# A change to a kernel

A Trainium2 kernel in raw Bass. Each change is traced through the code before it is run; then its result is given, and at the end why.

## The inputs

The reference program's inputs, by name, type and shape:

~~~text
x: float32 [6250, 256]
src: int32 [100000]
dst: int32 [100000]
edge_weight: float32 [100000]
L0_gnn_W0: float32 [256, 256]
L0_gnn_b0: float32 [256]
L0_gnn_g0: float32 [256]
L0_gnn_beta0: float32 [256]
L0_gnn_W1: float32 [256, 256]
L0_gnn_b1: float32 [256]
L0_gnn_g1: float32 [256]
L0_gnn_beta1: float32 [256]
L0_ffn_Wr: float32 [256, 8]
L0_ffn_br: float32 [8]
L0_ffn_ln_g: float32 [8, 256]
L0_ffn_ln_b: float32 [8, 256]
L0_ffn_W1: float32 [8, 256, 1024]
L0_ffn_b1: float32 [8, 1024]
L0_ffn_W2: float32 [8, 1024, 256]
L0_ffn_b2: float32 [8, 256]
L1_gnn_W_self: float32 [256, 256]
L1_gnn_b_self: float32 [256]
L1_gnn_W_msg: float32 [256, 256]
L1_gnn_b_msg: float32 [256]
L1_gnn_ln_gamma: float32 [256]
L1_gnn_ln_beta: float32 [256]
L1_ffn_attention_mask: float32 [8, 1, 1, 512]
L1_ffn_wr: float32 [256, 1]
L1_ffn_br: float32 [1]
L1_ffn_w1: float32 [256, 1024]
L1_ffn_b1: float32 [1024]
L1_ffn_w2: float32 [1024, 256]
L1_ffn_b2: float32 [256]
~~~

## The kernel

This version passes the check below. Parts that the changes do not touch are left out, as marked.

~~~python
from contextlib import ExitStack
import numpy as np
import concourse.bass as bass
from concourse import mybir
ALU = mybir.AluOpType
ACT = mybir.ActivationFunctionType
AX = mybir.AxisListType.X
F32 = mybir.dt.float32
BF16 = mybir.dt.bfloat16
F16 = mybir.dt.float16
U16 = mybir.dt.uint16
I32 = mybir.dt.int32
P = 128
N = 6250
D = 256
# ... lines 16 to 18 left out
NT = -(-N // P)
LAST = N - (NT - 1) * P
E = 100000
EC = 784
EROWS = E // EC
ETAIL = E - EROWS * EC
EU = 7
GROUPS = 4
SU = GROUPS * EU
HALF, QUARTERS = 4, 4
CH = EC
PLAN = HALF * QUARTERS
PIECES = -(-(E // P + NT) // (2 * PLAN)) * 2 * PLAN
QW = CH
# ... lines 33 to 40 stand in the diff
EVEN = EROWS // 16 * 16
KEYBITS = 13
# ... lines 43 to 45 left out
EX = 8
TOP = 2
FT = 256
MOE_TILES = (TOP * N + EX * (FT - 1)) // FT
KEEP = N // 2 - 1
MOD_TILES = -(-KEEP // FT)
MOD_COLS = MOD_TILES * FT // P
EPS = 1e-5
ROUNDS, WAYS = 4, 15
U = 7
# ... lines 56 to 63 stand in the diff
    def done(self, ins):
        ins.then_inc(self.sem, 1)
        self.n += 1
    def settle(self, but=0):
        self.eng.wait_ge(self.sem, self.base + self.n - but)
    def link(self, ins):
        self.done(ins)
        self.settle()
    def enter(self, i, per):
        self.start, self.per, self.base = self.n, per, i * per
    def leave(self, iterations):
        assert self.n - self.start == self.per, (self.n - self.start, self.per)
        self.n, self.base = self.start + iterations * self.per, 0
# ... lines 77 to 92 stand in the diff
    return dram[a * P:b * P, :].rearrange("(t p) d -> p t d", p=P)
class Program:
    def __init__(self, nc, ctx):
        self.nc, self.ctx, self.names, self.stage = nc, ctx, 0, ""
    def sb(self, name, shape, dt=F32, ctx=None):
        return (ctx or self.ctx).enter_context(self.nc.sbuf_tensor(self.stage + name, shape, dt))
    def ps(self, name, shape, ctx):
        return ctx.enter_context(self.nc.psum_tensor(self.stage + name, shape, F32))
    def sem(self, name, ctx):
        return self.nc.alloc_semaphore(self.stage + name)
def sort_edges_and_normalize(p, io, dram):
# ... lines 104 to 110 stand in the diff
        ones_row = p.plan[:, 0:MID // 2].bitcast(F16)
        pos = p.sb("pos", [P, EC], F32, ctx)
        pos_i = p.sb("pos_i", [P, EC], I32, ctx)
# ... lines 114 to 120 stand in the diff
        strip = p.sb("strip", [P, NT - 1 + TWICE], F16, ctx)
        chosen = p.sb("chosen", [TWICE, NT], F16, ctx)
# ... lines 123 to 125 left out
        fill = room[:, 0:2 * QW].bitcast(I32)
        zero = room[:, 2 * QW:2 * QW + 4 * D]
        wload = room[:, 2 * QW + 4 * D:2 * QW + 4 * D + 4 * KB * D].rearrange("p (k b d) -> p k b d", k=4, b=KB)
        xb = p.xb
        norm = RowNorm(p, ctx)
# ... lines 131 to 142 left out
        psw = [p.ps("psw", [P, 512], ctx), counted[:, 1, :]]
        s = lambda name: p.sem(name, ctx)
# ... lines 145 to 151 stand in the diff
            s("s_lane"), s("s_scaled"), s("s_hot"), s("s_placed"), s("s_whole"))
        s_seen, s_tools, s_mask, s_counted, s_full, s_excl, s_base, s_again, s_rank, s_pos = (
            s(n) for n in ("s_seen", "s_tools", "s_mask", "s_counted", "s_full", "s_excl", "s_base", "s_again", "s_rank",
                           "s_pos"))
        block = ctx.enter_context(nc.Block())
# ... lines 157 to 163 left out
        def _(pool):
# ... lines 165 to 179 left out
            nc.gpsimd.iota(p.part_no[:], [[0, 1]], base=0, channel_multiplier=1,
                           allow_small_or_imprecise_dtypes=True).then_inc(s_const, 1)
# ... lines 182 to 188 stand in the diff
                act.dma_start(wload[:, k, :, :], weights[k].rearrange("(b p) d -> p b d", p=P)).then_inc(s_wload, 16)
            for k in range(4):
# ... lines 191 to 196 left out
            with act.Fori(0, PLACED // U) as i:
                for j in range(U):
                    n = U * i + j
                    act.wait_ge(s_lane, n + 1)
                    for part, value in enumerate((edge_high, edge_low)):
                        nc.scalar.activation(hot[:, j, CH + part * P:CH + (part + 1) * P],
                                             hot[:, j, CH + 2 * P:CH + 3 * P], ACT.Copy,
                                             scale=value[:, bass.ds(n, 1)]).then_inc(s_scaled, 1)
            act.wait_ge(s_placed, U + PLACED + 2)
            nc.scalar.activation(p.edge_local[:, 0:CH].rearrange("p (b c) -> p b c", b=2),
                                 placed[0][:, :, 0:CH // 2], ACT.Copy, scale=float(LOW)).then_inc(s_whole, 1)
        @block.sync
        def _(sp):
            def load(out, source, sem):
                for a, b in ((0, EVEN), (EVEN, EROWS)):
                    sp.dma_start(out[a:b, :], source[a * EC:b * EC].rearrange("(p c) -> p c", c=EC)).then_inc(sem, 16)
                sp.dma_start(out[EROWS:EROWS + 1, 0:ETAIL],
                             source[EROWS * EC:E].rearrange("(a c) -> a c", a=1)).then_inc(sem, 16)
            sp.wait_ge(s_keyfill, 1)
            load(key[0], io["src"], s_keys0)
            sp.wait_ge(s_keyfill, 2)
            load(key[1], io["dst"], s_keys1)
            sp.wait_ge(s_keyfill, 3)
            load(weight, io["edge_weight"], s_keys1)
            sp.wait_ge(s_fill, 1)
            sp.dma_start(dram["table0"].rearrange("(p q) a -> p (q a)", p=P), fill[:, 0:QW]).then_inc(s_prefill, 16)
            sp.dma_start(dram["table1"].rearrange("(p q) a -> p (q a)", p=P), fill[:, :]).then_inc(s_prefill, 16)
            sp.wait_ge(s_xpad, 1)
            sp.dma_start(xb[:, 0:NT - 1, :], tiles(io["x"], 0, NT - 1)).then_inc(s_x, 16)
            sp.dma_start(xb[0:LAST, NT - 1, :], rows(io["x"], NT - 1, LAST)).then_inc(s_x, 16)
            sp.wait_ge(s_zero, 1)
            zeros = 0
            for name in ("moe_in", "moe_out"):
                flat = dram[name].rearrange("(g r) d -> g (r d)", r=4)
                total = flat.shape[0]
                first = 0 if name.endswith("in") else total - P // 4
                for g in range(first, total, P):
                    n = min(P, total - g)
                    sp.dma_start(flat[g:g + n, :], zero[0:n, :]).then_inc(s_zero, 16)
                    zeros += 1
            send_steps(sp, norm.made(), dram["xn"], xb, s_xnout)
            sp.wait_ge(s_xnout, 16 * STEPS)
# ... lines 239 to 246 left out
        def _(pe):
# ... lines 248 to 266 left out
            def rank(r):
                k, first, end, slots, order = runs[r]
                pe.wait_ge(s_base, k + 1)
                for t in range(NT):
# ... lines 271 to 274 left out
                    slot = slots[order[t % U]]
# ... lines 276 to 310 left out
        def _(dve):
            c = Chain(dve, s_dve)
            M = TWICE
            def count(k):
# ... lines 315 to 325 left out
                nc.vector.tensor_copy(full[0:M, :], running[0:M, EC - 1:EC]).then_inc(s_full, 1)
                dve.wait_ge(s_full, k + 1)
# ... lines 328 to 341 left out
            def rank(r):
                k, first, end, slots, order = runs[r]
# ... lines 344 to 351 left out
                with dve.Fori(0, STEPS) as i:
                    for u in range(U):
# ... lines 354 to 360 left out
                        nc.vector.copy_predicated(out, hit, slots[order[u]]).then_inc(s_pos, 1)
                dve.wait_ge(s_pos, 1 + NT * (r + 1))
            def places(part):
# ... lines 364 to 366 left out
            def address(k, part):
                nc.vector.scalar_tensor_tensor(out=addr[k][:, part], in0=lane[:, part], scalar=float(QW),
                                               in1=win_i[:, part], op0=ALU.mult, op1=ALU.add).then_inc(s_addr, 1)
            def tile_numbers(k):
# ... lines 371 to 374 left out
                c.link(nc.vector.tensor_copy(win[:], win_i[:]))
# ... lines 376 to 382 stand in the diff
            c.done(nc.vector.memset(p.ones[:], 1.0))
            c.done(nc.vector.memset(p.eps[:], EPS))
# ... lines 385 to 403 left out
            dve.wait_ge(s_keys0, 48)
# ... lines 405 to 411 stand in the diff
            address(0, part)
            rank(1)
            part = slice(SENT, EC)
# ... lines 415 to 417 left out
            c.link(nc.vector.tensor_single_scalar(pos_i[:, part], rec[0][:, part], LOWBITS, ALU.arith_shift_right))
            c.done(nc.vector.tensor_single_scalar(lane[:, part], rec[0][:, part], LOW - 1, ALU.bitwise_and))
            c.done(nc.vector.tensor_scalar(edge_high, pos_i[:, part], -float(NONE << (KEYBITS - LOWBITS)), None, ALU.add))
# ... lines 421 to 427 stand in the diff
            address(1, slice(0, EC))
            dve.wait_ge(s_const, 6)
            dve.wait_ge(s_x, 32)
            with dve.Fori(0, STEPS) as i:
                for u in range(U):
                    norm.take(flat(xb[:, bass.ds(U * i + u, 1), :]), U * i + u).then_inc(s_dve, 1)
# ... lines 434 to 452 left out
            dve.wait_ge(s_placed, U + PLACED + 1)
# ... lines 454 to 456 left out
            nc.vector.tensor_tensor(whole, whole, placed[1][:, :, 0:CH // 2], ALU.add).then_inc(s_whole, 1)
class RowNorm:
    def __init__(self, p, ctx):
        self.p = p
        tag = f"n{p.names}"
        p.names += 1
        self.stats = p.sb(tag + "stats", [P, NT, 6], F32, ctx)
        self.mean = p.sb(tag + "mean", [P, NT], F32, ctx)
        self.half = p.sb(tag + "half", [P, NT], F32, ctx)
        self.var = p.sb(tag + "var", [P, NT], F32, ctx)
        self.rstd = p.sb(tag + "rstd", [P, NT], F32, ctx)
        self.s_var = p.sem(tag + "s_var", ctx)
        self.s_std = p.sem(tag + "s_std", ctx)
        self.shift = p.sb(tag + "shift", [P, NT], F32, ctx)
        self.s_shift, self.s_by_dve, self.s_by_act = (p.sem(tag + x, ctx) for x in ("s_shift", "s_by_dve", "s_by_act"))
# ... lines 472 to 487 left out
    BY_DVE = 4
    def apply(self, dve, buf, out):
        v = self.p.nc.vector
        v.scalar_tensor_tensor(out=self.shift[:], in0=self.mean[:], scalar=-1.0, in1=self.rstd[:],
                               op0=ALU.mult, op1=ALU.mult).then_inc(self.s_shift, 1)
        with dve.Fori(0, STEPS) as i:
            for u in range(self.BY_DVE):
                t = bass.ds(U * i + u, 1)
                v.tensor_scalar(flat(out[:, t, :]), flat(buf[:, t, 0:D]), self.mean[:, t], self.rstd[:, t],
                                ALU.subtract, ALU.mult).then_inc(self.s_by_dve, 1)
    def apply_rest(self, act, buf, out):
        act.wait_ge(self.s_shift, 1)
        with act.Fori(0, STEPS) as i:
            for u in range(self.BY_DVE, U):
                t = bass.ds(U * i + u, 1)
                self.p.nc.scalar.activation(flat(out[:, t, :]), flat(buf[:, t, 0:D]), ACT.Identity,
                                            bias=self.shift[:, t], scale=self.rstd[:, t]).then_inc(self.s_by_act, 1)
# ... lines 505 to 509 left out
def flat(ap):
    return ap.rearrange("p a d -> p (a d)")
# ... lines 512 to 517 left out
class Binning:
    def __init__(self, p, ctx, bins, chunks):
# ... lines 520 to 572 left out
    def table(self, dve, c, k, row):
# ... lines 574 to 584 left out
def sum_over_edges(p, source, order, weighted, table, own=None):
    nc, v = p.nc, p.nc.vector
# ... lines 587 to 593 stand in the diff
        if weighted:
# ... lines 595 to 597 left out
        else:
# ... lines 599 to 614 stand in the diff
            s_put, s_flip, s_copied, s_own, s_taken, s_kept = (
# ... lines 616 to 618 left out
        if table is not None:
# ... lines 620 to 640 left out
            s_raw, s_dve, s_table, s_dense, s_ended, s_started, s_tiles, s_turned, s_kept_flip, s_low, s_high = (
# ... lines 642 to 646 left out
            parts = [(0, 512), (512, PIECES)]
            count_row = banks[1][0:1, PIECES - 512:PIECES - 512 + CH // EU]
        block = ctx.enter_context(nc.Block())
# ... lines 650 to 663 left out
        def _(sp):
            if table is not None:
                sp.dma_start(raw, table.rearrange("(p q) a -> p q a", p=P)).then_inc(s_raw, 16)
                sp.wait_ge(s_plan, 3)
            def step(i):
                _, used = nc.values_load_multi_w_load_instructions(
                    freed[:, bass.ds(GROUPS * i, GROUPS)], (mybir.EngineType.SP,), min_val=0, max_val=PIECES // HALF,
                    skip_runtime_bounds_check_because="the table counts groups of four pieces, from one up")
                for h in range(GROUPS):
                    if not (isinstance(i, int) and h < 2):
                        sp.wait_ge(s_sum, at_least_one(sp, used[h], PIECES // HALF))
                        sp.sem_inc(s_free, 1)
                    gate(sp, s_got[h], 16 * EU * i + 16 * EU, s_landed)
# ... lines 677 to 680 left out
        def _(act):
# ... lines 682 to 694 left out
            def step(i, owns):
                for h in range(GROUPS):
                    q = h // 2
                    if h % 2 == 0 and q < owns:
                        nc.scalar.activation(own_row[:, q, :], flat(p.xb[:, bass.ds(2 * i + q, 1), :]),
                                             ACT.Copy).then_inc(s_put, 1)
                    if q < owns:
                        if h % 2 == 0:
                            act.wait_ge(s_flip, 2 * i + q + 1)
                            nc.scalar.activation(own_flip[:, q, :], ps_flip[q][:, 0:D], ACT.Copy).then_inc(s_copied, 1)
                        else:
                            gate(act, s_own, 2 * i + q + 1, s_taken)
                            nc.scalar.activation(flat(p.xb[:, bass.ds(2 * i + q, 1), :]), ps_own[q][:, 0:D],
                                                 ACT.Copy).then_inc(s_kept, 1)
# ... lines 709 to 712 left out
        def _(pool):
            if not weighted:
# ... lines 715 to 734 stand in the diff
                pe.wait_ge(s_ended, 2)
                for half, (a, b) in enumerate(parts):
# ... lines 737 to 743 left out
                pe.wait_ge(s_dense, fields)
# ... lines 745 to 758 left out
                for b in range(BLOCKS):
                    first, end = BLOCK * b, BLOCK * b + reach[b]
# ... lines 761 to 772 left out
            pe.wait_ge(s_ready, 1)
            def step(i, owns):
                for k in range(PER):
# ... lines 776 to 783 left out
                    pe.wait_ge(s_landed, at_least_one(pe, need[k % QUARTERS], CH // EU))
                    pe.wait_ge(s_onehot, PER * i + k + 1)
# ... lines 786 to 809 left out
        def _(dve):
# ... lines 811 to 887 left out
            def build(k, c, built):
                out = onehot[:, k * HALF:(k + 1) * HALF, :]
                number = p.iota[:].unsqueeze(1).to_broadcast([P, HALF, P])
                local = p.edge_local[:, bass.ds(c, HALF)].unsqueeze(2).to_broadcast([P, HALF, P])
                ins = v.tensor_tensor(out, number, local, ALU.is_equal)
                if weighted:
                    ins.then_inc(s_built, 1)
                    dve.wait_ge(s_built, built)
                    weight = p.edge_weight[:, bass.ds(c, HALF)].unsqueeze(2).to_broadcast([P, HALF, P])
# ... lines 897 to 933 left out
class Project:
    def __init__(self, p, ctx, rhs, cols, put, take, then):
        self.p, self.rhs, self.cols, self.put, self.take, self.then = p, rhs, cols, put, take, then
        n = len(rhs)
        self.slots = p.sb("pr_rows", [P, U, n, D], F32, ctx)
        self.flip = p.sb("pr_flip", [P, U, n * D], F32, ctx)
        self.spare = p.sb("pr_spare", [P, 6], F32, ctx)
        self.ps_flip = [p.ps(f"pr_psflip{i}", [P, 512], ctx) for i in range(4)]
        self.ps_out = [p.ps(f"pr_psout{i}", [P, 512], ctx) for i in range(4)]
        self.s_put, self.s_flip, self.s_copied, self.s_out, self.s_taken = (
            p.sem(f"pr_{x}", ctx) for x in ("s_put", "s_flip", "s_copied", "s_out", "s_taken"))
# ... lines 945 to 1003 left out
    def act(self, act):
        nc, n = self.p.nc, len(self.rhs)
        for k in range(3):
            nc.scalar.activation(self.spare[:, 3 + k:4 + k], self.p.eps[:], ACT.Copy).then_inc(self.s_copied, 1)
        def tile(t, u, more):
            act.wait_ge(self.s_flip, t + 1)
# ... lines 1010 to 1059 stand in the diff
        deg = p.sb("g_deg", [P, NT], F32, ctx)
        norm, norm2 = RowNorm(p, ctx), RowNorm(p, ctx)
        def put(t, slots):
# ... lines 1063 to 1076 left out
        s_dve, s_scaled, s_active = s("s_dve"), s("s_scaled"), s("s_active")
        s_summed, s_centered, s_copy = s("s_summed"), s("s_centered"), s("s_copy")
        s_old = [s(f"s_old{u}") for u in range(U)]
        if scatters is not None:
            scatter = second_scatter(p, ctx)
        block = ctx.enter_context(nc.Block())
# ... lines 1083 to 1125 left out
        def _(pe):
            pr.pe(pe)
        @block.scalar
        def _(act):
            pr.act(act)
            norm.root(act)
            with act.Fori(0, STEPS) as i:
                for u in range(U):
                    act.wait_ge(s_scaled, U * i + u + 1)
                    out = flat(p.xb[:, bass.ds(U * i + u, 1), :]) if residual is None else active[:, u, :]
                    nc.scalar.activation(out, scaled[:, u, :], func).then_inc(s_active, 1)
            if residual is not None:
                norm2.root(act)
                norm2.apply_rest(act, p.acc, p.xb)
# ... lines 1140 to 1146 stand in the diff
                send_steps(sp, [(s_active, U)], copy, p.xb, s_copy)
                sp.wait_ge(s_copy, 16 * STEPS)
        else:
            @block.sync
            def _(sp):
                sp.wait_ge(pr.s_taken, NT + 3)
                for u in range(U):
                    sp.dma_start(old[:, u, :], rows(residual, u)).then_inc(s_old[u], 16)
                with sp.Fori(0, STEPS - 2) as i:
                    for u in range(U):
                        sp.wait_ge(s_summed, U * i + u + 1)
                        sp.dma_start(old[:, u, :], residual[bass.ds(P * (U * i + U + u), P), :]).then_inc(s_old[u], 16)
                for u in range(U):
                    t = U * (STEPS - 1) + u
                    n = LAST if t == NT - 1 else P
                    sp.wait_ge(s_summed, t - U + 1)
                    sp.dma_start(old[0:n, u, :], rows(residual, t, n)).then_inc(s_old[u], 16)
def route_to_experts(p):
    nc, v = p.nc, p.nc.vector
    with ExitStack() as outer:
        logits = p.sb("r_logits", [P, NT, EX], F32, outer)
        with ExitStack() as ctx:
# ... lines 1169 to 1175 left out
            s_dve = p.sem("r_s_dve", ctx)
            block = ctx.enter_context(nc.Block())
            @block.vector
            def _(dve):
                c = Chain(dve, s_dve)
                pr.dve(dve, c)
                p.norm_in.finish(dve, c)
            @block.tensor
            def _(pe):
                pr.pe(pe)
            @block.scalar
            def _(act):
                pr.act(act)
                p.norm_in.root(act)
        with ExitStack() as ctx:
# ... lines 1191 to 1193 left out
            first = p.sb("r_first", [P, NT], F32, ctx)
# ... lines 1195 to 1198 left out
            s_dve, s_gap, s_exp = (p.sem("r2_" + n, ctx) for n in ("s_dve", "s_gap", "s_exp"))
# ... lines 1200 to 1203 left out
            def _(pe):
                b.products(pe, 0, None, b.s_count)
            @block.scalar
            def _(act):
                act.wait_ge(s_gap, 1)
                nc.scalar.activation(gap[:], gap[:], ACT.Exp).then_inc(s_exp, 1)
            @block.vector
            def _(dve):
# ... lines 1212 to 1233 left out
                v.tensor_tensor(gap[:], top[1][:], top[0][:], ALU.subtract).then_inc(s_gap, 1)
# ... lines 1235 to 1251 left out
                c.link(v.tensor_tensor(p.tile_plan[0:1, 2:MOE_TILES, 1], p.tile_plan[0:1, 2:MOE_TILES, 0],
                                       p.tile_plan[0:1, 0:MOE_TILES - 2, 0], ALU.not_equal))
                dve.wait_ge(s_exp, 1)
                c.link(v.tensor_scalar(p.share[:, 0, :], gap[:], 1.0, None, ALU.add))
# ... lines 1256 to 1315 stand in the diff
                    t = U * i + u
                    x = flat(p.acc[:, bass.ds(t, 1), 0:D])
                    dve.wait_ge(s_got[u], 16 * choices * i + 16 * choices)
                    for k in range(choices - 1):
                        c.link(v.scalar_tensor_tensor(out=x, in0=got[:, u, k, :], scalar=share[:, k, bass.ds(t, 1)],
                                                      in1=x, op0=ALU.mult, op1=ALU.add))
                    k = choices - 1
# ... lines 1323 to 1329 stand in the diff
            norm.finish(dve, c)
            norm.apply(dve, p.acc, p.xb)
        @block.sync
        def _(sp):
            done_per = U * per_tile
            with sp.Fori(0, STEPS - 1) as i:
                sp.wait_ge(s_dve, done_per * i + done_per)
                sp.dma_start(sent[bass.ds(P * U * i, P * U), :].rearrange("(t p) d -> p t d", p=P),
                             p.acc[:, bass.ds(U * i, U), 0:D]).then_inc(s_sent, 16)
            sp.wait_ge(s_dve, done_per * STEPS)
            first = U * (STEPS - 1)
            sp.dma_start(tiles(sent, first, NT), p.acc[:, first:NT, 0:D]).then_inc(s_sent, 16)
            send_steps(sp, norm.made(), normed, p.xb, s_sent)
# ... lines 1343 to 1355 stand in the diff
            norm.apply_rest(act, p.acc, p.xb)
def ffn(p, source, result, count, weights, experts, func, scatters):
    nc, v = p.nc, p.nc.vector
    W1, W2, b1, b2 = weights
    with ExitStack() as ctx:
# ... lines 1361 to 1381 left out
        if scatters is not None:
            scatter = second_scatter(p, ctx)
        block = ctx.enter_context(nc.Block())
        pairs = (count - 4) // 2
# ... lines 1386 to 1507 left out
        def _(act):
            def tile(t, k, uses, left):
                if experts:
                    e = expert(act, t)
                for j in range(HB):
                    bias = flat(b1[:, bass.ds(e, 1), j:j + 1]) if experts else b1[:, j:j + 1]
                    if j % 2 == 0:
                        act.wait_ge(s_up, UPS * t + j // 2 + 1)
                    nc.scalar.activation(hT[:, k, j, :], ps_h[j // 2][:, j % 2, :], func, bias=bias).then_inc(s_act, 1)
            over_tiles(act, tile)
        @block.vector
        def _(dve):
# ... lines 1520 to 1533 left out
            def tile(t, k, uses, left):
# ... lines 1535 to 1541 left out
                for blk in range(2):
                    bias = flat(b2[:, bass.ds(e, 1), :]) if experts else b2[:]
                    v.tensor_tensor(y[:, k, blk, :], ps_y[k][:, blk, :], bias, ALU.add).then_inc(s_y, 1)
            over_tiles(dve, tile)
# ... lines 1546 to 1552 stand in the diff
        weight = p.share[:, 0, :]
        W1, W2, b1, b2 = weights
        w1, w2 = p.sb("f_w1", [P, KB, H], F32, outer), p.sb("f_w2", [P, HB, D], F32, outer)
        token, home, share = p.place_i[:, 0, 0:MOD_COLS], p.place_i[:, 1, 0:MOD_COLS], p.share[:, 1, 0:MOD_COLS]
        s_weights, s_base, s_kept = (p.sem("h_" + n, outer) for n in ("s_weights", "s_base", "s_kept"))
        with ExitStack() as ctx:
# ... lines 1559 to 1563 left out
            s_dve = p.sem("h_s_dve", ctx)
            block = ctx.enter_context(nc.Block())
            @block.vector
            def _(dve):
                pr.dve(dve, Chain(dve, s_dve))
            @block.tensor
            def _(pe):
                pr.pe(pe)
            @block.scalar
            def _(act):
                pr.act(act)
            @block.gpsimd
            def _(pool):
                for i in range(STEPS):
                    own = p.acc[:, U * i:U * i + U, 0:D]
                    nc.gpsimd.tensor_tensor(own, own, p.xb[:, U * i:U * i + U, :], ALU.add).then_inc(s_base, 1)
            @block.sync
            def _(sp):
                x_dram, base_dram = (pair.rearrange("(t p) (c d) -> c p t d", p=P, c=2)[c] for c in range(2))
                for i in range(STEPS):
                    t = slice(U * i, U * i + U)
                    sp.dma_start(x_dram[:, t, :], p.xb[:, t, :]).then_inc(s_kept, 16)
# ... lines 1586 to 1593 left out
                sp.dma_start(tiles(out, U * (STEPS - 1), NT - 1), p.acc[:, U * (STEPS - 1):NT - 1, 0:D]).then_inc(s_kept, 16)
                sp.dma_start(rows(out, NT - 1, LAST), p.acc[0:LAST, NT - 1, 0:D]).then_inc(s_kept, 16)
        with ExitStack() as ctx:
# ... lines 1597 to 1605 left out
            s_dve, s_n, s_sum, s_hot, s_found = (p.sem("h2_" + n, ctx) for n in ("s_dve", "s_n", "s_sum", "s_hot", "s_found"))
# ... lines 1607 to 1637 left out
            def _(sp):
                sp.wait_ge(s_weights, 32)
                sp.wait_ge(s_kept, 16 * (3 * STEPS + 1))
            @block.vector
            def _(dve):
# ... lines 1643 to 1668 left out
                def search(r, values, first):
                    c.link(v.memset(at, first))
                    for n in range(ROUNDS):
                        step = float((WAYS + 1) ** (ROUNDS - 1 - n))
# ... lines 1673 to 1740 left out
        with ExitStack() as ctx:
# ... lines 1742 to 1753 left out
            s_flip, s_xT, s_up, s_act, s_down, s_y, s_done, s_zero, s_sent = (
# ... lines 1755 to 1758 left out
            def _(pool):
                for t in range(MOD_TILES):
                    for blk in range(2):
                        pool.indirect_dma_start(held(t)[:, blk, :, :].rearrange("p k d -> p (k d)"), None, pair,
                                                bass.IndirectOffsetOnAxis(ap=token[:, 2 * t + blk:2 * t + blk + 1], axis=0)
                                                ).then_inc(s_x[t], 16)
                for t in range(MOD_TILES):
                    pool.wait_ge(s_done, 2 * t + 2)
                    for blk in range(2):
                        pool.indirect_dma_start(out, bass.IndirectOffsetOnAxis(ap=home[:, 2 * t + blk:2 * t + blk + 1], axis=0),
                                                held(t)[:, blk, 1, :], None, bounds_check=N - 1,
                                                oob_is_err=False).then_inc(s_sent, 16)
                pool.wait_ge(s_sent, 32 * MOD_TILES)
# ... lines 1772 to 1817 left out
            def _(act):
                for t in range(MOD_TILES):
                    for j in range(HB):
                        if j % 2 == 0:
                            act.wait_ge(s_up, UPS * t + j // 2 + 1)
                        nc.scalar.activation(hT[:, t % 2, j, :], ps_h[j // 2][:, j % 2, :], ACT.Gelu_apprx_tanh,
                                             bias=b1[:, j:j + 1]).then_inc(s_act, 1)
# ... lines 1825 to 1849 left out
def columns(ap):
    return ap.rearrange("(b p) -> p b", p=P)
def build(nc, io, out):
    dram = {name: nc.dram_tensor(name, shape, dt).ap() for name, shape, dt in (
        ("table0", (P * QW, 1), I32), ("table1", (P * QW, 2), I32), ("xn", (NT * P, D), F32),
        ("h1", (NT * P, D), F32), ("x2", (NT * P, D), F32),
        ("moe_in", (MOE_TILES * FT, D), F32), ("moe_out", (MOE_TILES * FT + P, D), F32),
        ("pair", (NT * P, 2 * D), F32))}
    with ExitStack() as ctx:
# ... lines 1859 to 1870 stand in the diff
        p.moe_b1, p.moe_b2, p.mod_b1 = p.sb("moe_b1", [P, EX, HB]), p.sb("moe_b2", [P, EX, D]), p.sb("mod_b1", [P, HB])
        row_params = {name: p.sb("row_" + name, [P, D]) for name in
# ... lines 1873 to 1877 left out
        p.norm_in, p.norm_out = RowNorm(p, ctx), RowNorm(p, ctx)
        p.table1 = dram["table1"]
# ... lines 1880 to 1889 left out
        for name, row in row_params.items():
# ... lines 1891 to 1894 left out
                make(p, *args)
# ... lines 1896 to 1909 stand in the diff
        stage("gnn2", gnn_dense, 3, False, None,
              row_params["L1_gnn_ln_gamma"], row_params["L1_gnn_ln_beta"], ACT.Gelu, dram["x2"], None, None)
        stage("half", modulate_half, dram["pair"], out,
              (io["L1_ffn_w1"], io["L1_ffn_w2"], p.mod_b1, row_params["L1_ffn_b2"][:]))
def kernel(**inputs):
# ... lines 1915 to 1917 left out
    arrays, io = {}, {}
    for name in INS:
        a = np.ascontiguousarray(inputs[name])
        arrays[f"in_{name}"] = a
        io[name] = nc.dram_tensor(f"in_{name}", a.shape, mybir.dt.from_np(a.dtype), kind="ExternalInput").ap()
# ... lines 1923 to 1926 left out
~~~

## The check

Each version is built for the chip and then run in the instruction-level simulator with its race detector on. The run must end, and the outputs must be finite and agree with the reference within bounds. A version can fail by a data race, a semaphore race, a deadlock, NaN or inf, wrong values, a read of memory that it has not written, or a refusal by the build. The simulator fills memory that was never written with NaN and refuses most reads of bytes that still belong to an earlier tile.

## Change 1, to the kernel above

~~~diff
--- before.py
+++ after.py
@@ -33,8 +33,7 @@
 BLOCK = 112
 BLOCKS = CH // BLOCK
 SE = 7
-SGROUPS = 7
-SSTEP = SGROUPS * SE
+FLYING = 7
 SENT = 392
 PLACED = EC - SENT
 MID = EC // 2
@@ -56,8 +55,8 @@
 STEPS = NT // U
 TWICE = 64 + NT
 assert CH % SU == 0 and CH * P >= E and BLOCKS * BLOCK == CH and BLOCK < P and CH < 1 << 10
-assert PLACED == MID and PLACED % U == 0 and SENT % SSTEP == 0
-assert STEPS * U == NT and EC % SSTEP == 0 and MOE_TILES % 2 == 0
+assert PLACED == MID and PLACED % U == 0
+assert STEPS * U == NT and MOE_TILES % 2 == 0
 class Chain:
     def __init__(self, eng, sem):
         self.eng, self.sem, self.n, self.base = eng, sem, 0, 0
@@ -77,16 +76,6 @@
 def gate(eng, sem, value, passed):
     eng.wait_ge(sem, value)
     eng.sem_inc(passed, 1)
-class PoolWait:
-    def __init__(self, p, pool, sem):
-        self.p, self.pool, self.sem = p, pool, sem
-        p.nc.gpsimd.memset(p.idle[:], 0.0).then_inc(sem, 1)
-        pool.wait_ge(sem, 1)
-    def __call__(self, sem, value, before):
-        self.pool.wait_ge(self.sem, before + 1)
-        self.pool.wait_ge(sem, value)
-        self.p.nc.gpsimd.tensor_tensor(self.p.idle[:, 0:1], self.p.idle[:, 1:2], self.p.idle[:, 1:2],
-                                       ALU.add).then_inc(self.sem, 1)
 def rows(dram, t, n=P):
     return dram[t * P:t * P + n, :]
 def tiles(dram, a, b):
@@ -104,7 +93,7 @@
     nc = p.nc
     with ExitStack() as ctx:
         key = [p.sb(f"key{k}", [P, EC], I32, ctx) for k in range(2)]
-        weight = p.weight1
+        weight = p.edge_weight[:, 0:EC]
         win_i = p.sb("win_i", [P, EC], I32, ctx)
         win = p.sb("win", [P, EC], F16, ctx)
         mask = p.sb("mask", [P, U, EC], F16, ctx)
@@ -114,7 +103,7 @@
         lane = p.sb("lane", [P, EC], I32, ctx)
         local = p.sb("local_sh", [P, EC], I32, ctx)
         addr = [p.sb("addr0", [P, EC], I32, ctx), p.addr1]
-        rec = [p.sb("rec0", [P, EC], I32, ctx), p.rec1]
+        rec = [p.sb("rec0", [P, EC], I32, ctx)[:], p.rec1[:, :, 0]]
         running, base_i = pos_i[:].bitcast(F32), lane
         before = p.sb("before16", [P, P], F16, ctx)
         before_twice = p.plan[0:NT, MID // 2:MID // 2 + TWICE].bitcast(F32)
@@ -145,7 +134,7 @@
         s_const, s_keys0, s_keys1, s_keyfill = s("s_const"), s("s_keys0"), s("s_keys1"), s("s_keyfill")
         s_dve, s_addr, s_fill, s_prefill = s("s_dve"), s("s_addr"), s("s_fill"), s("s_prefill")
         s_zero, s_xpad, s_x, s_xnout = s("s_zero"), s("s_xpad"), s("s_x"), s("s_xnout")
-        scatter = Scatter(p, ctx, dram["table0"], addr[0], [rec[0]])
+        scatter = Scatter(p, ctx, dram["table0"], addr[0], rec[0].unsqueeze(2))
         s_wload, s_wT, s_wcopied = s("s_wload"), s("s_wT"), s("s_wcopied")
         s_pool, s_small = s("s_pool"), s("s_small")
         s_lane, s_scaled, s_hot, s_placed, s_whole = (
@@ -182,7 +171,8 @@
             nc.gpsimd.iota(p.node_no[:], [[P, NT]], base=0, channel_multiplier=1,
                            allow_small_or_imprecise_dtypes=True).then_inc(s_const, 1)
             pool.wait_ge(s_prefill, 32)
-            scatter.run(pool, [(0, SENT // SSTEP, (s_addr, 1))])
+            pool.wait_ge(s_addr, 1)
+            scatter.run(pool, 0, SENT)
         @block.scalar
         def _(act):
             for k in range(4):
@@ -376,7 +366,7 @@
                 c.link(nc.vector.tensor_scalar(pos[:], win[:], float(NT), float(1 << 24), ALU.is_ge, ALU.mult))
             for k in range(2):
                 nc.vector.memset(key[k][:], (NT + 14) * P).then_inc(s_keyfill, 1)
-            nc.vector.memset(weight[:], 0.0).then_inc(s_keyfill, 1)
+            nc.vector.memset(weight, 0.0).then_inc(s_keyfill, 1)
             nc.vector.memset(fill, NONE << KEYBITS).then_inc(s_fill, 1)
             nc.vector.memset(xb[:, NT - 1, :], 0.0).then_inc(s_xpad, 1)
             nc.vector.memset(zero, 0.0).then_inc(s_zero, 1)
@@ -405,7 +395,8 @@
             tile_numbers(0)
             count(0)
             dve.wait_ge(s_keys1, 96)
-            c.link(nc.vector.tensor_tensor(rec[0][:], local[:], key[1][:], ALU.bitwise_or))
+            c.done(nc.vector.tensor_copy(p.rec1[:].bitcast(F32)[:, :, 1], weight))
+            c.link(nc.vector.tensor_tensor(rec[0], local[:], key[1][:], ALU.bitwise_or))
             rank(0)
             part = slice(0, SENT)
             places(part)
@@ -421,7 +412,7 @@
             c.settle()
             c.link(nc.vector.tensor_copy(edge_low, lane[:, part]))
             tile_numbers(1)
-            c.link(nc.vector.tensor_tensor(rec[1][:], local[:], key[0][:], ALU.bitwise_or))
+            c.link(nc.vector.tensor_tensor(rec[1], local[:], key[0][:], ALU.bitwise_or))
             count(1)
             rank(2)
             places(slice(0, EC))
@@ -587,7 +578,6 @@
     with ExitStack() as ctx:
         cols = D if weighted else D + 1
         fields = 2 if weighted else 1
-        row_slot = p.sb("row_slot", [P, SU], I32, ctx)
         got = p.sb("got", [P, SU, cols], F32, ctx)
         onehot = p.sb("onehot", [P, QUARTERS * HALF, P], F32, ctx)
         spare = p.sb("spare", [P, 4], F32, ctx)
@@ -599,16 +589,14 @@
             banks = [p.ps(f"sums{i}", [P, 512], ctx) for i in range(8)]
             sums = [[banks[half * HALF + j][:, 0:cols] for j in range(HALF)] for half in range(2)]
         s = lambda name: p.sem(name, ctx)
-        s_rows = [s(f"s_rows{h}") for h in range(GROUPS)]
         s_got = [s(f"s_got{h}") for h in range(GROUPS)]
         s_added = [s(f"s_added{j}") for j in range(HALF)]
-        s_filled, s_ready, s_built, s_onehot, s_sum = (
-            s("s_filled"), s("s_ready"), s("s_built"), s("s_onehot"), s("s_sum"))
+        s_ready, s_built, s_onehot, s_sum = s("s_ready"), s("s_built"), s("s_onehot"), s("s_sum")
         s_landed, s_free = s("s_landed"), s("s_free")
         if own is not None:
             own_rhs, own_biases = own
             own_row, own_flip = p.sb("own_row", [P, 2, D], F32, ctx), p.sb("own_flip", [P, 2, D], F32, ctx)
-            own_bias = p.weight1[0:1, 0:D]
+            own_bias = p.rec1[0:1, 0:D // 2, :].rearrange("a c f -> a (c f)").bitcast(F32)
             ps_flip = [p.ps(f"own_ps_flip{q}", [P, 512], ctx) for q in range(2)]
             ps_own = [p.ps(f"own_ps{q}", [P, 512], ctx) for q in range(2)]
             banks = banks + ps_flip + ps_own
@@ -715,20 +703,13 @@
                 pool.wait_ge(s_ready, 1)
             if table is not None:
                 pool.wait_ge(s_table, 1)
-            def step(i):
-                for h in range(GROUPS):
-                    if not isinstance(i, int):
-                        gate(pool, s_free, GROUPS * i - GROUPS + h + 1, s_filled)
-                    nc.gpsimd.tensor_copy(row_slot[:, h * EU:(h + 1) * EU],
-                                          p.edge_row[:, bass.ds(SU * i + h * EU, EU)]).then_inc(s_rows[h], 1)
-                    gate(pool, s_rows[h], i + 1, s_filled)
-                    for u in range(h * EU, (h + 1) * EU):
-                        pool.indirect_dma_start(
-                            got[:, u, 0:D], None, source,
-                            bass.IndirectOffsetOnAxis(ap=row_slot[:, u:u + 1], axis=0)).then_inc(s_got[h], 16)
-            step(0)
-            with pool.Fori(1, CH // SU) as i:
-                step(i)
+            for g in range(CH // EU):
+                if g >= GROUPS:
+                    pool.wait_ge(s_free, g - GROUPS + 1)
+                for c in range(EU * g, EU * (g + 1)):
+                    pool.indirect_dma_start(got[:, c % SU, 0:D], None, source,
+                                            bass.IndirectOffsetOnAxis(ap=p.edge_row[:, c:c + 1], axis=0)
+                                            ).then_inc(s_got[g % GROUPS], 16)
         @block.tensor
         def _(pe):
             if table is not None:
@@ -1010,50 +991,23 @@
             nc.scalar.activation(self.flip[:, u, :], self.ps_flip[BANK[u]][:, 0:n * D], ACT.Copy).then_inc(self.s_copied, 1)
         self.steps(act, tile)
 class Scatter:
-    def __init__(self, p, ctx, table, addr, fields):
-        self.p, self.table, self.source, self.fields = p, table, addr, fields
-        self.addr = p.sb("sc_addr", [P, SSTEP], I32, ctx)
-        self.rec = p.sb("sc_rec", [P, SSTEP, len(fields)], I32, ctx)
-        self.s_idle = p.sem("sc_s_idle", ctx)
-        self.s_slot = [p.sem(f"sc_s_slot{h}", ctx) for h in range(SGROUPS)]
-        self.s_sent = [p.sem(f"sc_s_sent{h}", ctx) for h in range(SGROUPS)]
-    def run(self, pool, parts):
-        p, copies = self.p, 1 + len(self.fields)
-        start = parts[0][0]
-        ready = PoolWait(p, pool, self.s_idle)
-        def fill(h, step):
-            slots, columns = slice(h * SE, (h + 1) * SE), bass.ds(SSTEP * step + h * SE, SE)
-            pairs = [(self.addr[:, slots], self.source[:, columns])]
-            pairs += [(self.rec[:, slots, k], field[:, columns]) for k, field in enumerate(self.fields)]
-            for out, value in pairs:
-                if value.dtype == F32:
-                    out = out.bitcast(F32)
-                p.nc.gpsimd.tensor_copy(out, value).then_inc(self.s_slot[h], 1)
-        def send(h):
-            for u in range(h * SE, (h + 1) * SE):
-                pool.indirect_dma_start(self.table, bass.IndirectOffsetOnAxis(ap=self.addr[:, u:u + 1], axis=0),
-                                        self.rec[:, u, :], None, bounds_check=P * QW - 1,
-                                        oob_is_err=False).then_inc(self.s_sent[h], 16)
-        for n, (first, end, gate) in enumerate(parts):
-            if gate is not None:
-                pool.wait_ge(*gate)
-            if n == 0:
-                for h in range(SGROUPS):
-                    fill(h, start)
-                    pool.wait_ge(self.s_slot[h], copies)
-                    send(h)
-                first += 1
-            with pool.Fori(first - start - 1, end - start - 1) as k:
-                for h in range(SGROUPS):
-                    ready(self.s_sent[h], 16 * SE * k + 16 * SE, 2 * (SGROUPS * k + h))
-                    pool.wait_ge(self.s_idle, 2 * (SGROUPS * k + h) + 2)
-                    fill(h, start + 1 + k)
-                    ready(self.s_slot[h], copies * k + 2 * copies, 2 * (SGROUPS * k + h) + 1)
-                    send(h)
-        for h in range(SGROUPS):
-            pool.wait_ge(self.s_sent[h], 16 * SE * (parts[-1][1] - start))
+    def __init__(self, p, ctx, table, addr, rec):
+        self.p, self.table, self.addr, self.rec = p, table, addr, rec
+        self.s_sent = [p.sem(f"sc_s_sent{h}", ctx) for h in range(FLYING)]
+    def run(self, pool, first, end):
+        sent = [0] * FLYING
+        for c in range(first, end):
+            h = (c - first) // SE % FLYING
+            if (c - first) % SE == 0 and sent[h]:
+                pool.wait_ge(self.s_sent[h], sent[h])
+            sent[h] += 16
+            pool.indirect_dma_start(self.table, bass.IndirectOffsetOnAxis(ap=self.addr[:, c:c + 1], axis=0),
+                                    self.rec[:, c, :], None, bounds_check=P * QW - 1,
+                                    oob_is_err=False).then_inc(self.s_sent[h], 16)
+        for h in range(FLYING):
+            pool.wait_ge(self.s_sent[h], sent[h])
 def second_scatter(p, ctx):
-    return Scatter(p, ctx, p.table1, p.addr1, [p.rec1, p.weight1])
+    return Scatter(p, ctx, p.table1, p.addr1, p.rec1)
 def gnn_dense(p, wk, mean_of_edges, row_bias, gamma, beta, func, residual, copy, scatters):
     nc, v = p.nc, p.nc.vector
     with ExitStack() as ctx:
@@ -1140,7 +1094,7 @@
         if scatters is not None:
             @block.gpsimd
             def _(pool):
-                scatter.run(pool, [(*scatters, None)])
+                scatter.run(pool, *scatters)
         if residual is None:
             @block.sync
             def _(sp):
@@ -1256,60 +1210,42 @@
                 c.link(v.reciprocal(p.share[:, 0, :], p.share[:, 0, :]))
                 c.link(v.tensor_tensor(p.share[:, 1, :], gap[:], p.share[:, 0, :], ALU.mult))
 def dispatch(p, into, places, choices):
-    nc, v = p.nc, p.nc.vector
+    nc = p.nc
     with ExitStack() as ctx:
-        row = p.sb("d_row", [P, U, D], F32, ctx)
-        slot = p.sb("d_slot", [P, U, TOP], I32, ctx)
-        s = lambda name: p.sem("d_" + name, ctx)
-        s_idle, s_start = s("s_idle"), s("s_start")
-        s_full = [s(f"s_full{u}") for u in range(U)]
-        s_sent = [s(f"s_sent{u}") for u in range(U)]
+        s_sent = p.sem("d_s_sent", ctx)
         block = ctx.enter_context(nc.Block())
+        norm = p.norm_in
         @block.vector
         def _(dve):
-            def fill(t, u):
-                x = flat(p.xb[:, bass.ds(t, 1), :])
-                v.tensor_scalar(row[:, u, :], x, p.norm_in.mean[:, bass.ds(t, 1)],
-                                p.norm_in.rstd[:, bass.ds(t, 1)], ALU.subtract, ALU.mult).then_inc(s_full[u], 1)
-                for k in range(choices):
-                    v.tensor_copy(slot[:, u, k:k + 1], p.place_i[:, k, bass.ds(t, 1)]).then_inc(s_full[u], 1)
-            for u in range(U):
-                fill(u, u)
-            with dve.Fori(0, STEPS - 1) as i:
-                for u in range(U):
-                    dve.wait_ge(s_sent[u], 16 * choices * i + 16 * choices)
-                    fill(U * i + U + u, u)
+            norm.apply(dve, p.xb, p.xb)
+        @block.scalar
+        def _(act):
+            norm.apply_rest(act, p.xb, p.xb)
         @block.gpsimd
         def _(pool):
-            ready = PoolWait(p, pool, s_idle)
-            with pool.Fori(0, STEPS) as i:
-                for u in range(U):
-                    ready(s_full[u], (choices + 1) * i + choices + 1, U * i + u)
-                    for k in range(choices):
-                        pool.indirect_dma_start(into[0:places, :], bass.IndirectOffsetOnAxis(ap=slot[:, u, k:k + 1], axis=0),
-                                                row[:, u, :], None, bounds_check=places - 1,
-                                                oob_is_err=False).then_inc(s_sent[u], 16)
-            for u in range(U):
-                pool.wait_ge(s_sent[u], 16 * choices * STEPS)
+            for t in range(NT):
+                i, u = divmod(t, U)
+                if u < norm.BY_DVE:
+                    pool.wait_ge(norm.s_by_dve, norm.BY_DVE * i + u + 1)
+                else:
+                    pool.wait_ge(norm.s_by_act, (U - norm.BY_DVE) * i + u - norm.BY_DVE + 1)
+                for k in range(choices):
+                    pool.indirect_dma_start(into[0:places, :], bass.IndirectOffsetOnAxis(ap=p.place_i[:, k, t:t + 1], axis=0),
+                                            p.xb[:, t, :], None, bounds_check=places - 1,
+                                            oob_is_err=False).then_inc(s_sent, 16)
+            pool.wait_ge(s_sent, 16 * choices * NT)
 def combine(p, source, choices, share, norm, sent, normed):
     nc, v = p.nc, p.nc.vector
     with ExitStack() as ctx:
         got = p.sb("c_got", [P, U, TOP, D], F32, ctx)
-        slot = p.sb("c_slot", [P, U, TOP], I32, ctx)
         s = lambda name: p.sem("c_" + name, ctx)
-        s_idle, s_dve, s_sent = s("s_idle"), s("s_dve"), s("s_sent")
+        s_dve, s_sent = s("s_dve"), s("s_sent")
         per_tile = choices + 1
-        s_slot = [s(f"s_slot{u}") for u in range(U)]
         s_got = [s(f"s_got{u}") for u in range(U)]
         block = ctx.enter_context(nc.Block())
         @block.vector
         def _(dve):
             c = Chain(dve, s_dve)
-            def fill(t, u):
-                for k in range(choices):
-                    v.tensor_copy(slot[:, u, k:k + 1], p.place_i[:, k, bass.ds(t, 1)]).then_inc(s_slot[u], 1)
-            for u in range(U):
-                fill(u, u)
             with dve.Fori(0, STEPS) as i:
                 c.enter(i, U * per_tile)
                 for u in range(U):
@@ -1323,7 +1259,6 @@
                     c.done(v.scalar_tensor_tensor(out=x, in0=got[:, u, k, :], scalar=share[:, k, bass.ds(t, 1)],
                                                   in1=x, op0=ALU.mult, op1=ALU.add))
                     c.settle()
-                    fill(t + U, u)
                     c.done(norm.take(x, t))
             c.leave(STEPS)
             c.settle()
@@ -1343,13 +1278,13 @@
             sp.wait_ge(s_sent, 16 * 2 * STEPS)
         @block.gpsimd
         def _(pool):
-            ready = PoolWait(p, pool, s_idle)
-            with pool.Fori(0, STEPS) as i:
-                for u in range(U):
-                    ready(s_slot[u], choices * i + choices, U * i + u)
-                    for k in range(choices):
-                        pool.indirect_dma_start(got[:, u, k, :], None, source,
-                                                bass.IndirectOffsetOnAxis(ap=slot[:, u, k:k + 1], axis=0)).then_inc(s_got[u], 16)
+            for t in range(NT):
+                if t >= U:
+                    pool.wait_ge(s_dve, per_tile * (t - U) + choices)
+                for k in range(choices):
+                    pool.indirect_dma_start(got[:, t % U, k, :], None, source,
+                                            bass.IndirectOffsetOnAxis(ap=p.place_i[:, k, t:t + 1], axis=0)
+                                            ).then_inc(s_got[t % U], 16)
         @block.scalar
         def _(act):
             norm.root(act)
@@ -1546,7 +1481,7 @@
         if scatters is not None:
             @block.gpsimd
             def _(pool):
-                scatter.run(pool, [(*scatters, None)])
+                scatter.run(pool, *scatters)
 def modulate_half(p, pair, out, weights):
     nc, v = p.nc, p.nc.vector
     with ExitStack() as outer:
@@ -1859,12 +1794,12 @@
         p = Program(nc, ctx)
         p.ident, p.before, p.upto, p.ones, p.iota = (p.sb(n, [P, P]) for n in ("ident", "before", "upto", "ones", "iota"))
         p.chunk_no, p.part_no, p.node_no = p.sb("chunk_no", [P, PIECES]), p.sb("part_no", [P, 1]), p.sb("node_no", [P, NT])
-        p.eps, p.idle = p.sb("eps", [P, 1]), p.sb("idle", [1, 2])
+        p.eps = p.sb("eps", [P, 1])
         p.acc, p.xb = p.sb("acc", [P, NT, D + 1]), p.sb("xb", [P, NT, D])
         p.edge_row = p.sb("edge_row", [P, CH], I32)
         p.edge_local, p.edge_weight = (p.sb(n, [P, PIECES + PLAN]) for n in ("edge_local", "edge_weight"))
-        p.addr1, p.rec1, p.weight1 = p.sb("addr1", [P, EC], I32), p.sb("rec1", [P, EC], I32), p.sb("weight1", [P, EC])
-        p.place_i, p.share = p.sb("place_i", [P, TOP, NT + U], I32), p.sb("share", [P, TOP, NT])
+        p.addr1, p.rec1 = p.sb("addr1", [P, EC], I32), p.sb("rec1", [P, EC, 2], I32)
+        p.place_i, p.share = p.sb("place_i", [P, TOP, NT], I32), p.sb("share", [P, TOP, NT])
         p.wT, p.Wr, p.mod_wr = p.sb("wT", [P, 4, KB, D]), p.sb("Wr", [P, KB, EX]), p.sb("mod_wr", [P, KB, 1])
         p.br, p.mod_br = p.sb("br", [P, EX]), p.sb("mod_br", [P, 1])
         p.ln_g, p.ln_b = p.sb("ln_g", [P, KB, EX]), p.sb("ln_b", [P, KB, EX])
@@ -1896,14 +1831,14 @@
         stage("sort", sort_edges_and_normalize, io, dram)
         stage("sum0", sum_over_edges, dram["xn"], 0, False, dram["table0"])
         stage("gnn0", gnn_dense, 0, True, row_params["L0_gnn_b0"], row_params["L0_gnn_g0"],
-              row_params["L0_gnn_beta0"], ACT.Silu, None, dram["h1"], (0, 2))
+              row_params["L0_gnn_beta0"], ACT.Silu, None, dram["h1"], (0, EC // 8))
         stage("sum1", sum_over_edges, dram["h1"], 0, False, None)
         stage("gnn1", gnn_dense, 1, True, row_params["L0_gnn_b1"], row_params["L0_gnn_g1"],
-              row_params["L0_gnn_beta1"], ACT.Silu, io["x"], None, (2, 4))
+              row_params["L0_gnn_beta1"], ACT.Silu, io["x"], None, (EC // 8, EC // 4))
         stage("route", route_to_experts)
         stage("moe_in", dispatch, dram["moe_in"], MOE_TILES * FT, TOP)
         stage("moe", ffn, dram["moe_in"], dram["moe_out"], MOE_TILES,
-              (io["L0_ffn_W1"], io["L0_ffn_W2"], p.moe_b1, p.moe_b2), True, ACT.Gelu, (4, EC // SSTEP))
+              (io["L0_ffn_W1"], io["L0_ffn_W2"], p.moe_b1, p.moe_b2), True, ACT.Gelu, (EC // 4, EC))
         stage("moe_out", combine, dram["moe_out"], TOP, p.share, p.norm_out, dram["x2"], dram["xn"])
         stage("sum2", sum_over_edges, dram["xn"], 1, True, dram["table1"],
               ([p.wT[:, 2, kb, :] for kb in range(KB)], [row_params["L1_gnn_b_self"], row_params["L1_gnn_b_msg"]]))
~~~

### Trace

1. Hunks in order.
 - Constants: `SGROUPS`/`SSTEP` go, `FLYING = 7` arrives, and two asserts shrink.
 - `PoolWait` is removed.
 - Sort: `weight` becomes `p.edge_weight[:, 0:EC]`, `rec[1]` becomes `p.rec1[:, :, 0]`, a copy fills `p.rec1` field 1, and the scatter call changes.
 - `sum_over_edges`: `row_slot`, `s_rows` and `s_filled` go, `own_bias` moves into `rec1`, and the gather loop is unrolled with indices straight from `p.edge_row`.
 - `Scatter`: no staging; unrolled, seven semaphores.
 - `dispatch`: normalizes `p.xb` in place and sends from it.
 - `combine`: no `slot`; Pool waits on `s_dve`.
 - Persistent buffers: `weight1` and `idle` go, `rec1` doubles, `place_i` loses U columns.
 - Stage ranges are now in columns.

2. Does the new `weight` fit and get written before its read? PIECES is ceil(830/32)*32 = 832, so `edge_weight` has 848 columns and the slice takes 784. `memset(weight, 0.0)` is the third `s_keyfill` increment, and SP waits 3 before `load(weight, ..., s_keys1)`. The dst and weight loads give 6*16 = 96, and DVE waits `s_keys1` 96 before the copy. Rows 0..126 and 432 columns of row 127 come from the load; the rest is zero from the memset. All bytes are written.

3. Is the copy into `rec1` ordered? `c.done(tensor_copy(...[:, :, 1], weight))` is followed by `c.link`, whose settle covers both, so the weight bytes are consumed before anything later on DVE. Field 0 is written by `tensor_tensor(rec[1], ...)`, also linked. The field order (record, weight bits) matches the old list `[p.rec1, p.weight1]`, and an F32-to-F32 copy into the bitcast view keeps the value. Some scratch definitions of the sort are left out; the printed lines show no other use of `edge_weight` there.

4. Sort scatter: is `rec[0]` complete when Pool sends? `rec[0]` is linked before `rank(0)` and `address(0, part)`, and the latter gives `s_addr` 1. Pool waits `s_prefill` 32 and `s_addr` 1, then takes columns 0..391. `rec[0].unsqueeze(2)` sliced `[:, c, :]` is [P, 1], matching `table0`'s row of one; `address(1, ...)` writes another buffer. Ordered.

5. Scatter semaphores, sort run: 56 groups of 7. Group 0 (c=0..6) uses h=0 and brings `sent[0]` to 112. Group 7 (c=49) waits 112 and then adds up to 224. The last group, 55, has h=6, and every h ends at 8*112 = 896, which the tail waits for. Can a wait be met by a later DMA's partial increments? The Trainium skill's DMA page warns of that for shared semaphores, but each wait asks for everything issued so far on that h, and nothing later is issued before it passes. The other runs cover 0..98, 98..196 and 196..784: 14, 14 and 84 groups, 2, 2 and 12 per semaphore. Together they cover 784 columns once.

6. Sum gather: `pool.wait_ge(s_free, g - GROUPS + 1)`. Group 4 waits 1, group 50 waits 47, group 111 waits 108. The old form for i=1, h=0 was 4-4+1 = 1, the same count. SP makes its first `s_free` increment at (0, 2), so value f comes at SP step f+1. Group g therefore starts after SP step g-2 has begun, by when SP has passed its `s_got` gates through step g-3, including g-4, the same semaphore's previous group. So the SP wait `16*EU*i + 16*EU` cannot be filled by mixed groups. The last value on each is 28*112 = 3136, reached on both sides.

7. Is `edge_row` stable under the direct reads? The waits on `s_ready` and `s_table` stand before the loop, and the removed `tensor_copy` had only those in front of its first read too. The copy's own wait, `s_rows`, guarded `row_slot`, which is gone. The lines that write `edge_row` are left out; the printed lines show nothing rewriting it while gathers fly. In `sum1` the table is None and the contents come from `sum0`.

8. `own_bias`: `rec1[0:1, 0:128, :]` flattens to 256 contiguous words, equal to D. The last reader of `rec1` as records is the moe scatter, which waits for all its sends; `sum2` comes after it. No overlap.

9. `dispatch`: `norm.apply(dve, p.xb, p.xb)` computes `shift`, increments `s_shift`, then DVE does u=0..3 and ACT u=4..6 after `s_shift` 1. `mean` and `rstd` were already read in the old dispatch, so they are finished in the route stage. No printed line applies `norm_in` before this, so its `s_shift`, `s_by_dve` and `s_by_act` start at 0. Pool waits: t=0 needs `s_by_dve` 1; t=4 needs `s_by_act` 1; t=24 (i=3, u=3) needs `s_by_dve` 16; t=48 (i=6, u=6) needs `s_by_act` 21. Totals are 28 and 21. Each tile is finished before it is sent, and no later instruction of the block rewrites it.

10. Is un-normalized `xb` needed afterwards? `combine` accumulates into `p.acc` and then `norm.apply(dve, p.acc, p.xb)` with `apply_rest` rewrite `xb`. The moe stage takes its source from `dram["moe_in"]`; its printed lines do not read `xb`. Losing the raw values does no harm.

11. Does sending 98 DMAs without throttling matter? The final wait is 16*2*49 = 1568, the exact total. The Trainium skill's hang page names overflow of the Pool descriptor carveout by complex patterns; here each DMA has 128 row descriptors per side, 12544 over the stage. At 16 bytes that is about 196 KiB per direction, against 16 partitions of 16 KiB (256 KiB). Completion descriptors, 16 each, bring it to 14112 of 16384. It fits even if none drains.

12. `combine`: per tile DVE makes choices+1 = 3 increments, the last multiply-add being the second, settled before `take`. Tile t's reads of `got` are done at 3t+2. Pool for t=7 waits 2, for t=27 waits 62, for t=48 waits 125. The total is 147, so none is out of reach. DVE waits `s_got[u]` at 32*(i+1), and the next pair on that u is issued only after those reads. `c.leave` still sees 21 per trip, because the removed `fill` used another semaphore.

13. `place_i` with NT columns: the reads are t ≤ 48 and 0:MOD_COLS = 0:26. The read at t+U went with `fill`. Its filling lines are left out, and the printed lines show no index past 48.

14. Legality: static Pool waits before indirect DMAs occur in `modulate_half` as well, and operands are SBUF columns with [P, 1] indices. Space: `rec1` +3136 bytes balances `weight1`, and all other changes shrink.

15. The riskiest new access is the in-place `xb`, read by DMA while two engines write it; the per-tile waits on `s_by_dve` and `s_by_act` close it. The slot reuse of `got` is closed by `per_tile * (t - U) + choices`. No fault follows from the printed lines; the remaining risk lies in the left-out aliases of `edge_weight` and fills of `place_i`. The forecast is a pass.

Verdict before the run: it passes the check (chance of passing: 86 in 100).

### Result

The version passed the check. It also gave the right result on a Trainium2 chip.

## Why change 1 passed

A near version failed with a semaphore race:

~~~text
SemaphoreRace: Pool (I-237) waits for semaphore $127 sort_sc_s_sent >= 112, which can be met by Pool (I-69) (incremented it to 16), Pool (I-72) (incremented it to 32), Pool (I-75) (incremented it to 48), Pool (I-78) (incremented it to 64), Pool (I-81) (incremented it to 80), Pool (I-84) (incremented it to 96), Pool (I-87) (incremented it to 112) and also by Pool (I-216) (incremented it to 800), Pool (I-219) (incremented it to 816), Pool (I-222) (incremented it to 832), Pool (I-225) (incremented it to 848), Pool (I-228) (incremented it to 864), Pool (I-231) (incremented it to 880), Pool (I-234) (incremented it to 896): on hardware the wait may pass after either.
~~~

From that version to this one:

~~~diff
--- before.py
+++ after.py
@@ -34,5 +34,5 @@
 BLOCKS = CH // BLOCK
 SE = 7
-FLYING = 7 * SE
+FLYING = 7
 SENT = 392
 PLACED = EC - SENT
@@ -994,13 +994,17 @@
     def __init__(self, p, ctx, table, addr, rec):
         self.p, self.table, self.addr, self.rec = p, table, addr, rec
-        self.s_sent = p.sem("sc_s_sent", ctx)
+        self.s_sent = [p.sem(f"sc_s_sent{h}", ctx) for h in range(FLYING)]
     def run(self, pool, first, end):
+        sent = [0] * FLYING
         for c in range(first, end):
-            if (c - first) % SE == 0 and c - first > FLYING:
-                pool.wait_ge(self.s_sent, 16 * (c - first - FLYING))
+            h = (c - first) // SE % FLYING
+            if (c - first) % SE == 0 and sent[h]:
+                pool.wait_ge(self.s_sent[h], sent[h])
+            sent[h] += 16
             pool.indirect_dma_start(self.table, bass.IndirectOffsetOnAxis(ap=self.addr[:, c:c + 1], axis=0),
                                     self.rec[:, c, :], None, bounds_check=P * QW - 1,
-                                    oob_is_err=False).then_inc(self.s_sent, 16)
-        pool.wait_ge(self.s_sent, 16 * (end - first))
+                                    oob_is_err=False).then_inc(self.s_sent[h], 16)
+        for h in range(FLYING):
+            pool.wait_ge(self.s_sent[h], sent[h])
 def second_scatter(p, ctx):
     return Scatter(p, ctx, p.table1, p.addr1, p.rec1)
~~~

The easy place to break is the scatter's throttle. Several indirect DMAs are in flight together and a wait must mean that one particular group has landed. In the near version every DMA counted on one `s_sent`. Its first wait comes at c - first = 56 and asks for 16*(56-49) = 112. By then 56 DMAs worth 896 are issued. The message names the first seven (16 to 112) and also seven later ones (800 to 896): the later ones' increments can fill the count while a DMA of the first group is still unfinished.

The rule is in the message, and the Trainium skill's DMA page gives the hardware ground: completion is not in issue order, so two DMAs in flight on one semaphore can pass a wait early.

Here `h = (c - first) // SE % FLYING` gives each of seven groups in flight its own semaphore, and `pool.wait_ge(self.s_sent[h], sent[h])` asks for all that has been issued on it. At c - first = 49 that is 112 of 112, so only those seven DMAs can meet it. The closing loop waits for every full total, 896 each in the sort stage. The replaced scatter had one `s_sent` per group as well.

The trace in hindsight. Step 5 decided it: "each wait asks for everything issued so far on that h" is the property that the near version lacked. Step 15 ranked the in-place `xb` as the riskiest access and named the slot reuse of `got` beside it, while the near version failed at step 5's place.



Steps 3, 7 and 13 rested on left-out lines, about `edge_weight` aliases, the writers of `edge_row` and the filling of `place_i`; the pass and the right result on the chip settle these for this run. Step 11's count (12544 row descriptors plus 1568 give 14112 of 16384) is an estimate of the ring; the chip run shows that the 98 unthrottled DMAs did complete.

To carry over. When a change throttles DMAs by waiting for older ones while newer ones are in flight, check that each wait asks for the whole count issued so far on its semaphore, or that the increments it leaves out are ordered after those it counts; otherwise a partial count on a shared semaphore can be met by the newer DMAs.
